# A change to a kernel

A Trainium2 kernel in raw Bass. Each change is traced through the code before it is run; then its result is given, and at the end why.

## The inputs

From the reference program:

~~~python
kernel_name = 'mk_conv_seq_d2_conv_nchw128_r4_f4dc82'
~~~

The reference program's inputs, by name, type and shape:

~~~text
x: float32 [32, 32, 16, 16]
L0_conv_ln1_w: float32 [32]
L0_conv_ln2_w: float32 [32]
L0_conv_dw_w: float32 [16, 1, 3, 3]
L0_conv_dw_b: float32 [16]
L0_conv_qkvl_w: float32 [32, 16, 1, 1]
L0_conv_qkvl_b: float32 [32]
L0_conv_fc1_w: float32 [128, 32, 1, 1]
L0_conv_fc1_b: float32 [128]
L0_conv_pos_w: float32 [128, 1, 3, 3]
L0_conv_pos_b: float32 [128]
L0_conv_fc2_w: float32 [32, 128, 1, 1]
L0_conv_fc2_b: float32 [32]
L1_conv_Wq: float32 [32, 32]
L1_conv_bq: float32 [32]
L1_conv_Wk: float32 [32, 32]
L1_conv_bk: float32 [32]
L1_conv_Wv: float32 [32, 32]
L1_conv_bv: float32 [32]
~~~

## The kernel

This version passes the check below.

~~~python
from contextlib import ExitStack
import concourse.bass as bass
from concourse import mybir
ALU = mybir.AluOpType
ACT = mybir.ActivationFunctionType
F32 = mybir.dt.float32
AX_X = mybir.AxisListType.X
P = 128
C = 32
G = P // C
B = 32
SIDE = 16
NPIX = SIDE * SIDE
HALVES = 2
BH = B // G // HALVES
COLS = BH * NPIX
BANK = 512
NB = COLS // BANK
C2, C4 = C // 2, C // 4
HID = 128
ROW = SIDE + 1
PROWS = (SIDE + 2) * BH + 1
PADDED = PROWS * ROW
INNER = BH * ROW + 1
ROWS = SIDE * BH
PAIRS = BH // 2
CLASSES = 4
POOLED = NPIX // 4
UNITS = BH * G
TILES = HALVES * G
BATCH_ORDER = [0, 2, 1, 3]
LN_EPS = 1e-5
TAPS = [(dy, dx) for dy in (-1, 0, 1) for dx in (-1, 0, 1)]
CENTRE = 4
ATTN_TAP_ORDER = [4, 0, 1, 2, 3, 5, 6, 7, 8]
ATTN_PE_TAPS = 4
ATTN_DVE_TAPS = len(ATTN_TAP_ORDER) - ATTN_PE_TAPS
ATTN_STEPS = NB * ATTN_PE_TAPS
MLP_PE_TAPS = [2, 2, 2, 2, 3, 3, 3, 4]
def mlp_tap_order():
    order, tail = [], []
    for i in range(TILES):
        own = [(i, tap) for tap in range(MLP_PE_TAPS[i], 9)]
        lead = own[:len(own) // 2]
        for j in range(max(len(tail), len(lead))):
            order += tail[j:j + 1] + lead[j:j + 1]
        tail = own[len(own) // 2:]
    return order + tail
TAP_ORDER = mlp_tap_order()
TAPS_DONE = {at: n + 1 for n, at in enumerate(TAP_ORDER)}
DVE_AT = {"m1": TAPS_DONE[0, 8], "X0": TAPS_DONE[3, 8] + 4, "keys0": TAPS_DONE[3, 8] + 6,
          "values0": TAPS_DONE[3, 8] + 8}
TAPS_AFTER_UNIT = [0, 0, 1, 1, 1, 1, 1, 1, 1, 1, 1, 1, 0, 0, 0, 0]
CONV7_AT = (3, 6)
EXP_PARTS = [range(0, 3), range(3, 9), range(9, UNITS)]
AV_LAG = 9
def columns(sizes):
    at, out = 0, {}
    for name, n in sizes:
        out[name] = (at, at + n)
        at += n
    return out, at
FIRST_COLS, FIRST_N = columns([("centre", P), ("ident", P), ("mean", P), ("ln1_w", 1), ("ln2_w", 1)])
SECOND_COLS, SECOND_N = columns([
    ("attn_w", 9), ("attn_b", 1), ("qk_w", 2 * G * C4),
    ("qk_brow", 2 * G * C4), ("ones", P), ("pool", CLASSES * P), ("keep", P), ("is_v", 1),
    ("attn_taps", ATTN_PE_TAPS * P),
])
THIRD_COLS, THIRD_N = columns([
    ("fc1_w", G * HID), ("fc1_b", 1), ("mlp_taps", P * 9), ("pos_w", 9), ("pos_b", 1),
    ("fc2_w", C), ("fc2_b", 1), ("wq", P), ("wk", P), ("wv", P), ("bq", 1), ("bk", 1), ("bv", P),
    ("minus_own", G),
])
def build(nc, x_in, first_in, second_in, third_in, out):
    with ExitStack() as ctx:
        def sb(name, shape):
            return ctx.enter_context(nc.sbuf_tensor(name, shape, F32))
        def sem(name):
            return ctx.enter_context(nc.semaphore(name))
        def half_sems(name):
            return [sem(f"{name}{H}") for H in range(HALVES)]
        ps = ctx.enter_context(nc.psum_tensor("ps", [P, 8, BANK], F32))
        x = sb("x", [P, HALVES, COLS])
        first = sb("first", [P, FIRST_N])
        second = sb("second", [P, SECOND_N])
        third = sb("third", [P, THIRD_N])
        padded = sb("padded", [P, HALVES * (1 + G), PADDED])
        acc = sb("acc", [P, TILES, COLS])
        eps_col = sb("eps_col", [P, 1])
        qk_tok = sb("qk_tok", [P, HALVES, PAIRS * CLASSES * 2 * G * C4])
        kf = sb("kf", [P, HALVES, PAIRS, P])
        qf = sb("qf", [P, HALVES, PAIRS, G * C4])
        att = sb("att", [P, HALVES, BH, C4])
        att_max = sb("att_max", [P, HALVES, BH])
        att_sum = sb("att_sum", [P, HALVES, BH])
        att_inv = sb("att_inv", [P, HALVES, BH])
        att_blocks = sb("att_blocks", [P, HALVES, BH, P])
        mix_w = sb("mix_w", [P, HALVES, BH, P])
        res1 = sb("res1", [P, HALVES, COLS])
        skip = sb("skip", [P, HALVES, COLS])
        m = sb("m", [P, HALVES, COLS])
        X = sb("X", [P, HALVES, COLS])
        v_tok = sb("v_tok", [P, HALVES * BH, 2, G, C])
        prob = sb("prob", [P, 2, G, 2, NPIX])
        k_bias = sb("k_bias", [P, G])
        smin = sb("smin", [P, HALVES * UNITS, 2])
        psum_row = sb("psum_row", [P, HALVES * BH, 2, G])
        inv_row = sb("inv_row", [P, HALVES * BH, 2, G])
        y_out = sb("y_out", [P, HALVES * BH, NPIX])
        def attn_acc(H):
            return acc[:, G * H, :]
        def squares(H):
            return acc[:, G * H + 1, :]
        def rstd(H):
            return acc[:, G * H + 2, :]
        def norm_parity(H):
            return acc[:, G * H + 3, :].rearrange("p (k n) -> p k n", k=CLASSES)
        def k_split(H):
            lo = HALVES + G * H
            return padded[:, lo:lo + G, :].rearrange("p n c -> p (n c)")[:, 0:G * COLS].rearrange(
                "p (g c) -> p g c", g=G)
        def c1(name):
            return first[:, FIRST_COLS[name][0]:FIRST_COLS[name][1]]
        def c2(name):
            return second[:, SECOND_COLS[name][0]:SECOND_COLS[name][1]]
        def c3(name):
            return third[:, THIRD_COLS[name][0]:THIRD_COLS[name][1]]
        def big(H):
            return ps[:, 4 * H:4 * H + NB, :]
        def conv_banks(H):
            return ps[:, 4 * H + NB:4 * H + 2 * NB, :]
        def small(H, which):
            return ps[:, 4 * H + NB + which, :]
        def flat(banks):
            return banks.rearrange("p n c -> p (n c)")
        def tap_view(buf, tap, bank=None):
            dy, dx = TAPS[tap]
            off = INNER + dy * BH * ROW + dx
            n = ROWS if bank is None else ROWS // NB
            off += 0 if bank is None else bank * n * ROW
            return padded[:, buf, off:off + n * ROW].rearrange("p (r s) -> p r s", s=ROW)[:, :, 0:SIDE]
        def rows(ap):
            return ap.rearrange("p (r s) -> p r s", s=SIDE)
        def by_batch(ap):
            return ap.rearrange("p (y b s) -> p b y s", b=BH, s=SIDE)
        def score_bank(H, u):
            return u % 3 if H == 0 else (4, 5, 6, 0, 1, 2)[u % 6]
        SCORES_AHEAD = (3, 6)
        def av_bank(H, b):
            return 3 if H == 0 else (7, 3)[b % 2]
        x_loaded = half_sems("x_loaded")
        first_loaded, second_loaded, third_loaded = sem("first_loaded"), sem("second_loaded"), sem("third_loaded")
        eps_set, attn_border_zeroed, kf_zeroed, blocks_zeroed, mlp_border_zeroed = (
            sem("eps_set"), sem("attn_border_zeroed"), sem("kf_zeroed"), sem("blocks_zeroed"),
            sem("mlp_border_zeroed"))
        centred, squared, var_ready, log_ready, rstd_ready, normed = (
            half_sems("centred"), half_sems("squared"), half_sems("var_ready"), half_sems("log_ready"),
            half_sems("rstd_ready"), half_sems("normed"))
        parity_split, qk_proj, qk_gelu, k_pooled, q_pooled, q_scaled = (
            half_sems("parity_split"), half_sems("qk_proj"), half_sems("qk_gelu"), half_sems("k_pooled"),
            half_sems("q_pooled"), half_sems("q_scaled"))
        att_scores, att_exp_in, att_exp, att_placed, att_turned, mix_ready = (
            half_sems("att_scores"), half_sems("att_exp_in"), half_sems("att_exp"), half_sems("att_placed"),
            half_sems("att_turned"), half_sems("mix_ready"))
        attn_conv_pe, attn_gelu, mixed, res1_ready = (
            half_sems("attn_conv_pe"), half_sems("attn_gelu"), half_sems("mixed"), half_sems("res1_ready"))
        attn_sum, skip_ready = half_sems("attn_sum"), half_sems("skip_ready")
        fc1_done, hid_gelu, conv_pe, conv_sum, conv_gelu = (
            sem("fc1_done"), sem("hid_gelu"), sem("conv_pe"), sem("conv_sum"), sem("conv_gelu"))
        fc2_done, X_ready = half_sems("fc2_done"), half_sems("X_ready")
        q_proj, q_ready, k_proj, k_low_ready, k_ready, v_proj, v_ready = (
            half_sems("q_proj"), half_sems("q_ready"), half_sems("k_proj"), half_sems("k_low_ready"),
            half_sems("k_ready"), half_sems("v_proj"), half_sems("v_ready"))
        k_bias_ready = sem("k_bias_ready")
        scores_done, min_ready, exp_done, v_scaled, av_done, y_ready, stored = (
            sem("scores_done"), sem("min_ready"), sem("exp_done"), sem("v_scaled"), sem("av_done"),
            sem("y_ready"), sem("stored"))
        dve_chain = sem("dve_chain")
        block = ctx.enter_context(nc.Block())
        @block.sync
        def _(sp):
            for H in range(HALVES):
                sp.dma_start(x[:, H, :], x_in[:, H * COLS:(H + 1) * COLS]).then_inc(x_loaded[H], 16)
            sp.dma_start(second[:, :], second_in).then_inc(second_loaded, 16)
            sp.dma_start(third[:, :], third_in).then_inc(third_loaded, 16)
            for beta in range(HALVES * BH):
                sp.wait_ge(y_ready, beta + 1)
                sp.dma_start(out[:, beta * NPIX:(beta + 1) * NPIX], y_out[:, beta, :]).then_inc(stored, 16)
            sp.wait_ge(stored, 16 * HALVES * BH)
        @block.gpsimd
        def _(pool):
            def zero_border(lo, hi, zeroed):
                tiles = padded[:, lo:hi, :]
                last_rows = (PROWS - 1 - BH) * ROW
                pool.memset(tiles[:, :, 0:BH * ROW], 0.0).then_inc(zeroed, 1)
                pool.memset(tiles[:, :, last_rows:PADDED], 0.0).then_inc(zeroed, 1)
                pool.memset(tiles[:, :, BH * ROW:last_rows].rearrange("p n (r s) -> p n r s", s=ROW)[:, :, :, 0:1],
                            0.0).then_inc(zeroed, 1)
            pool.memset(eps_col[:, :], LN_EPS).then_inc(eps_set, 1)
            zero_border(0, HALVES, attn_border_zeroed)
            pool.memset(kf[:, :, :, :], 0.0).then_inc(kf_zeroed, 1)
            pool.memset(att_blocks[:, :, :, :], 0.0).then_inc(blocks_zeroed, 1)
            zero_border(HALVES, HALVES + TILES, mlp_border_zeroed)
            pool.wait_ge(third_loaded, 16)
            for H in range(HALVES):
                pool.wait_ge(res1_ready[H], 1)
                pool.tensor_scalar(skip[:, H, :].rearrange("p (b y s) -> p b y s", b=BH, s=SIDE),
                                   by_batch(res1[:, H, :]), c3("fc2_b"), None, ALU.add).then_inc(skip_ready[H], 1)
        @block.tensor
        def _(pe):
            def centre(ln, H, src):
                for n in range(NB):
                    last = pe.matmul(big(H)[:, n, :], c1("centre"), src[:, H, n * BANK:(n + 1) * BANK],
                                     start=True, stop=True)
                last.then_inc(centred[H], 1)
            def variance(ln, H):
                pe.wait_ge(squared[H], ln + 1)
                for n in range(NB):
                    last = pe.matmul(big(H)[:, n, :], c1("mean"), squares(H)[:, n * BANK:(n + 1) * BANK],
                                     start=True, stop=True)
                last.then_inc(var_ready[H], 1)
            def qk(H):
                pe.wait_ge(parity_split[H], 1)
                pe.matmul(small(H, 0), c2("ones")[0:1, :],
                          c2("qk_brow")[0:1, :].unsqueeze(1).to_broadcast([1, PAIRS * CLASSES, 2 * G * C4]),
                          start=True, stop=False)
                for pair in range(PAIRS):
                    for cl in range(CLASSES):
                        at = (pair * CLASSES + cl) * 2 * G * C4
                        last = pe.matmul(small(H, 0)[:, at:at + 2 * G * C4],
                                         norm_parity(H)[:, cl, pair * P:(pair + 1) * P],
                                         c2("qk_w"), start=False, stop=(pair, cl) == (PAIRS - 1, CLASSES - 1))
                last.then_inc(qk_proj[H], 1)
            def attn_conv(H, first_step, last_step):
                pe.wait_ge(normed[H], 1)
                for step in range(first_step, last_step):
                    n, i = step // ATTN_PE_TAPS, step % ATTN_PE_TAPS
                    last = pe.matmul(big(H)[:, n, :], c2("attn_taps")[:, i * P:(i + 1) * P],
                                     tap_view(H, ATTN_TAP_ORDER[i], n), start=i == 0, stop=i == ATTN_PE_TAPS - 1)
                if last_step == ATTN_STEPS:
                    last.then_inc(attn_conv_pe[H], 1)
            def pool_queries(H):
                pe.wait_ge(qk_gelu[H], 1)
                q_cols = qk_tok[:, H, :].rearrange("p (a k w d) -> p a k w d", a=PAIRS, k=CLASSES, w=2)
                for cl in range(CLASSES):
                    last = pe.matmul(small(H, 1)[:, 64:64 + PAIRS * G * C4], c2("pool")[:, cl * P:(cl + 1) * P],
                                     q_cols[:, :, cl, 0, :], start=cl == 0, stop=cl == CLASSES - 1)
                last.then_inc(q_pooled[H], 1)
            def channel_scores(H):
                pe.wait_ge(k_pooled[H], 1)
                pe.wait_ge(q_scaled[H], 1)
                for b in BATCH_ORDER:
                    pair, half = b // 2, b % 2
                    lo = POOLED * half
                    last = pe.matmul(small(H, half)[:, 128 + pair * G * C4:128 + (pair + 1) * G * C4],
                                     kf[lo:lo + POOLED, H, pair, :], qf[lo:lo + POOLED, H, pair, :],
                                     start=True, stop=True)
                last.then_inc(att_scores[H], 1)
            def turn(H):
                pe.wait_ge(att_placed[H], 1)
                for b in range(BH):
                    last = pe.transpose(small(H, 0)[:, b * P:(b + 1) * P], att_blocks[:, H, b, :], c1("ident"))
                last.then_inc(att_turned[H], 1)
            def mix(H):
                pe.wait_ge(mix_ready[H], 1)
                pe.wait_ge(attn_gelu[H], 1)
                for s, b in enumerate(BATCH_ORDER):
                    at = b * NPIX
                    last = pe.matmul(big(H)[:, at // BANK, at % BANK:at % BANK + NPIX], mix_w[:, H, s, :],
                                     by_batch(attn_acc(H))[:, b, :, :], start=True, stop=True)
                last.then_inc(mixed[H], 1)
            def centre2(H):
                pe.wait_ge(res1_ready[H], 1)
                centre(1, H, res1)
            def fc1(i):
                H, g = i // G, i % G
                if g == 0:
                    pe.wait_ge(normed[H], 2)
                else:
                    pe.wait_ge(hid_gelu, i)
                w = c3("fc1_w")[:, g * HID:(g + 1) * HID]
                for n in range(NB):
                    last = pe.matmul(big(H)[:, n, :], w, m[:, H, n * BANK:(n + 1) * BANK], start=True, stop=True)
                last.then_inc(fc1_done, 1)
            def conv(i, banks=range(NB)):
                H, g = i // G, i % G
                pe.wait_ge(hid_gelu, i + 1)
                if g >= 1:
                    pe.wait_ge(conv_sum, TAPS_DONE[i - 1, MLP_PE_TAPS[i - 1]])
                for n in banks:
                    for tap in range(MLP_PE_TAPS[i]):
                        last = pe.matmul(conv_banks(H)[:, n, :], c3("mlp_taps")[:, tap * P:(tap + 1) * P],
                                         tap_view(HALVES + i, tap, n), start=tap == 0,
                                         stop=tap == MLP_PE_TAPS[i] - 1)
                if banks[-1] == NB - 1:
                    last.then_inc(conv_pe, 1)
            def fc2(H):
                pe.wait_ge(conv_gelu, G * (H + 1))
                for n in range(NB):
                    for part in range(2):
                        for g in range(G):
                            i = G * H + g
                            h = padded[:, HALVES + i, INNER:INNER + ROWS * ROW].rearrange(
                                "p (y b s) -> p b y s", b=BH, s=ROW)[:, :, :, 0:SIDE]
                            rhs = (h, by_batch(acc[:, i, :]))[part][:, 2 * n:2 * n + 2, :, :]
                            last = pe.matmul(big(H)[C * g:C * (g + 1), n, :], c3("fc2_w"), rhs,
                                             start=part == 0, stop=part == 1)
                last.then_inc(fc2_done[H], 1)
            def channel_proj(name, done, H, banks):
                for n in range(NB):
                    last = pe.matmul(banks[:, n, :], c3(name), X[:, H, n * BANK:(n + 1) * BANK],
                                     start=True, stop=True)
                last.then_inc(done[H], 1)
            def queries_and_keys(H):
                pe.wait_ge(X_ready[H], 1)
                channel_proj("wq", q_proj, H, big(H))
                channel_proj("wk", k_proj, H, conv_banks(H))
            def values(H):
                if H == 0:
                    pe.wait_ge(q_ready[0], 1)
                else:
                    pe.wait_ge(exp_done, UNITS)
                for b in range(BH):
                    for jt in range(2):
                        at = (2 * b + jt) * P
                        last = pe.matmul(ps[:, at // BANK, at % BANK:at % BANK + P],
                                         X[:, H, at:at + P], c3("wv"),
                                         start=True, stop=True)
                last.then_inc(v_proj[H], 1)
            def scores(H, u):
                b, g = u // G, u % G
                ahead = SCORES_AHEAD[H]
                if u == 0:
                    pe.wait_ge(q_ready[H], 1)
                    pe.wait_ge(k_ready[H], 1)
                    if H == 0:
                        pe.wait_ge(v_ready[0], 1)
                if H == 1 and u == 3:
                    pe.wait_ge(v_ready[1], 1)
                if u >= ahead:
                    pe.wait_ge(exp_done, UNITS * H + u - ahead + 1)
                for jt in range(2):
                    at = b * NPIX + jt * P
                    last = pe.matmul(ps[:, score_bank(H, u), jt * NPIX:(jt + 1) * NPIX],
                                     k_split(H)[:, g, at:at + P], m[:, H, b * NPIX:(b + 1) * NPIX],
                                     start=True, stop=True)
                last.then_inc(scores_done, 1)
            def weighted_values(H, b):
                beta = BH * H + b
                pe.wait_ge(v_scaled, beta + 1)
                if beta > 0 and (H, b) != (1, 0):
                    pe.wait_ge(y_ready, beta if H == 0 else max(BH, beta - 1))
                for jt in range(2):
                    for g in range(G):
                        last = pe.matmul(ps[C * g:C * (g + 1), av_bank(H, b), 0:NPIX], v_tok[:, beta, jt, g, :],
                                         prob[:, beta % 2, g, jt, :], start=jt == 0, stop=jt == 1)
                last.then_inc(av_done, 1)
            pe.wait_ge(first_loaded, 16)
            for H in range(HALVES):
                pe.wait_ge(x_loaded[H], 16)
                centre(0, H, x)
                variance(0, H)
            pe.wait_ge(second_loaded, 16)
            pe.wait_ge(attn_border_zeroed, 3)
            attn_conv(0, 0, 2)
            qk(0)
            attn_conv(0, 2, 4)
            pool_queries(0)
            attn_conv(0, 4, 5)
            pe.wait_ge(kf_zeroed, 1)
            channel_scores(0)
            attn_conv(0, 5, ATTN_STEPS)
            qk(1)
            pe.wait_ge(blocks_zeroed, 1)
            turn(0)
            attn_conv(1, 0, 2)
            pool_queries(1)
            attn_conv(1, 2, 3)
            mix(0)
            attn_conv(1, 3, 6)
            channel_scores(1)
            centre2(0)
            attn_conv(1, 6, ATTN_STEPS)
            variance(1, 0)
            turn(1)
            pe.wait_ge(third_loaded, 16)
            pe.wait_ge(mlp_border_zeroed, 3)
            mix(1)
            fc1(0)
            centre2(1)
            conv(0)
            variance(1, 1)
            fc1(1)
            fc1(2)
            conv(1)
            fc1(3)
            conv(2)
            fc1(4)
            conv(3)
            fc1(5)
            conv(4)
            fc1(6)
            conv(5)
            fc2(0)
            queries_and_keys(0)
            conv(6, range(0, 1))
            values(0)
            conv(6, range(1, NB))
            fc1(7)
            for u in range(UNITS):
                scores(0, u)
                if u == CONV7_AT[0]:
                    conv(7, range(0, 1))
                if u == CONV7_AT[1]:
                    conv(7, range(1, NB))
                if u >= 6 and u % G == 2:
                    weighted_values(0, (u - 6) // G)
            weighted_values(0, BH - 1)
            fc2(1)
            queries_and_keys(1)
            values(1)
            for u in range(UNITS):
                scores(1, u)
                if u >= AV_LAG and (u - AV_LAG) % G == 0:
                    weighted_values(1, (u - AV_LAG) // G)
            for b in range((UNITS - 1 - AV_LAG) // G + 1, BH):
                weighted_values(1, b)
        @block.scalar
        def _(act):
            def square(ln, H):
                act.wait_ge(centred[H], ln + 1)
                act.activation(squares(H), flat(big(H)), ACT.Square).then_inc(squared[H], 1)
            def inverse_root(ln, H):
                act.wait_ge(var_ready[H], ln + 1)
                act.activation(rstd(H), flat(big(H)), ACT.Ln, bias=eps_col[:, :]).then_inc(log_ready[H], 1)
                act.wait_ge(log_ready[H], ln + 1)
                act.activation(rstd(H), rstd(H), ACT.Exp, scale=-0.5).then_inc(rstd_ready[H], 1)
            def split_parities(H):
                act.wait_ge(normed[H], 1)
                whole = padded[:, H, INNER:INNER + ROWS * ROW].rearrange("p (y b s) -> p b y s", b=BH, s=ROW)
                for cl in range(CLASSES):
                    last = act.activation(
                        norm_parity(H)[:, cl, :].rearrange("p (b i j) -> p b i j", b=BH, j=SIDE // 2),
                        whole[:, :, cl // 2::2, cl % 2:SIDE:2], ACT.Copy)
                last.then_inc(parity_split[H], 1)
            def qk_act(H):
                act.wait_ge(qk_proj[H], 1)
                act.activation(qk_tok[:, H, :], small(H, 0), ACT.Gelu).then_inc(qk_gelu[H], 1)
            def scale_queries(H):
                act.wait_ge(q_pooled[H], 1)
                act.activation(qf[:, H, :, :].rearrange("p a d -> p (a d)"),
                               small(H, 1)[:, 64:64 + PAIRS * G * C4], ACT.Copy, scale=1.0 / 9.0
                               ).then_inc(q_scaled[H], 1)
            def channel_exp(H):
                act.wait_ge(att_exp_in[H], 1)
                act.activation(att[:, H, :, :], att[:, H, :, :], ACT.Exp).then_inc(att_exp[H], 1)
            def attn_act(H):
                act.wait_ge(second_loaded, 16)
                act.wait_ge(attn_sum[H], ATTN_DVE_TAPS + 1)
                act.activation(attn_acc(H), attn_acc(H), ACT.Gelu, bias=c2("attn_b")).then_inc(attn_gelu[H], 1)
            def hidden(i):
                act.wait_ge(fc1_done, i + 1)
                act.activation(tap_view(HALVES + i, CENTRE), rows(flat(big(i // G))),
                               ACT.Gelu, bias=c3("fc1_b")).then_inc(hid_gelu, 1)
            def conv_act(i):
                act.wait_ge(conv_sum, TAPS_DONE[i, 8])
                act.activation(acc[:, i, :], acc[:, i, :], ACT.Gelu, bias=c3("pos_b")).then_inc(conv_gelu, 1)
            def queries(H):
                act.wait_ge(q_proj[H], 1)
                act.activation(m[:, H, :], flat(big(H)), ACT.Identity, bias=c3("bq")).then_inc(q_ready[H], 1)
            def high_keys(H):
                act.wait_ge(k_bias_ready, 1)
                act.wait_ge(k_low_ready[H], 1)
                for g in range(2, G):
                    last = act.activation(k_split(H)[:, g, :], flat(conv_banks(H)),
                                          ACT.Identity, scale=c3("minus_own")[:, g:g + 1], bias=k_bias[:, g:g + 1])
                last.then_inc(k_ready[H], 1)
            def pixel_exp(H, units):
                for u in units:
                    b, g = u // G, u % G
                    beta, unit = BH * H + b, UNITS * H + u
                    act.wait_ge(min_ready, unit + 1)
                    if g == 0 and beta >= 2:
                        act.wait_ge(av_done, beta - 1)
                    for jt in range(2):
                        last = act.activation(prob[:, beta % 2, g, jt, :],
                                              ps[:, score_bank(H, u), jt * NPIX:(jt + 1) * NPIX],
                                              ACT.Exp, scale=-1.0, bias=smin[:, unit, jt:jt + 1],
                                              accum_out=psum_row[:, beta, jt, g:g + 1])
                    last.then_inc(exp_done, 1)
            act.dma_start(first[:, :], first_in).then_inc(first_loaded, 16)
            act.preload_act_table_set("natural_log_exp_and_others")
            act.wait_ge(eps_set, 1)
            square(0, 0)
            inverse_root(0, 0)
            square(0, 1)
            split_parities(0)
            inverse_root(0, 1)
            split_parities(1)
            act.preload_act_table_set("gelu_and_others")
            qk_act(0)
            scale_queries(0)
            act.preload_act_table_set("natural_log_exp_and_others")
            channel_exp(0)
            act.preload_act_table_set("gelu_and_others")
            qk_act(1)
            attn_act(0)
            scale_queries(1)
            act.preload_act_table_set("natural_log_exp_and_others")
            channel_exp(1)
            square(1, 0)
            inverse_root(1, 0)
            act.preload_act_table_set("gelu_and_others")
            attn_act(1)
            act.wait_ge(third_loaded, 16)
            hidden(0)
            square(1, 1)
            act.preload_act_table_set("natural_log_exp_and_others")
            inverse_root(1, 1)
            act.preload_act_table_set("gelu_and_others")
            hidden(1)
            hidden(2)
            conv_act(0)
            hidden(3)
            hidden(4)
            conv_act(1)
            hidden(5)
            conv_act(2)
            hidden(6)
            conv_act(3)
            queries(0)
            high_keys(0)
            hidden(7)
            for i, units in enumerate(EXP_PARTS):
                conv_act(G + i)
                act.preload_act_table_set("natural_log_exp_and_others")
                pixel_exp(0, units)
                act.preload_act_table_set("gelu_and_others")
            conv_act(TILES - 1)
            act.preload_act_table_set("natural_log_exp_and_others")
            queries(1)
            high_keys(1)
            pixel_exp(1, range(UNITS))
        @block.vector
        def _(dve):
            count = [0]
            def link(ins):
                count[0] += 1
                ins.then_inc(dve_chain, 1)
                dve.wait_ge(dve_chain, count[0])
            def attn_taps(H, js):
                for j in js:
                    tap = ATTN_TAP_ORDER[ATTN_PE_TAPS + j]
                    w = c2("attn_w")[:, tap:tap + 1]
                    if j == 0:
                        dve.wait_ge(normed[H], 1)
                        dve.tensor_scalar(rows(attn_acc(H)), tap_view(H, tap), w, None, ALU.mult
                                          ).then_inc(attn_sum[H], 1)
                    else:
                        dve.wait_ge(attn_sum[H], j)
                        dve.scalar_tensor_tensor(out=rows(attn_acc(H)), in0=tap_view(H, tap), scalar=w,
                                                 in1=rows(attn_acc(H)), op0=ALU.mult, op1=ALU.add
                                                 ).then_inc(attn_sum[H], 1)
            def add_pe_taps(H):
                dve.wait_ge(attn_conv_pe[H], 1)
                dve.wait_ge(attn_sum[H], ATTN_DVE_TAPS)
                dve.tensor_tensor(attn_acc(H), attn_acc(H), flat(big(H)), ALU.add).then_inc(attn_sum[H], 1)
            def pool_keys(H):
                dve.wait_ge(qk_gelu[H], 1)
                k_cols = qk_tok[:, H, :].rearrange("p (a k w g d) -> p a w g d k", a=PAIRS, k=CLASSES, w=2, g=G)
                for pair in range(PAIRS):
                    ins = dve.tensor_reduce(
                        kf[:, H, pair, :].rearrange("p (g s) -> p g s", g=G)[:, :, C - C4:C],
                        k_cols[:, pair, 1, :, :, :], AX_X, ALU.max)
                ins.then_inc(k_pooled[H], 1)
            def softmax_in(H):
                dve.wait_ge(att_scores[H], 1)
                blocks = conv_banks(H)[:, :, 128:128 + PAIRS * G * C4].rearrange(
                    "p h (a g d) -> p h a g d", a=PAIRS, g=G)
                for g in range(G):
                    ins = dve.tensor_copy(
                        att[C * g:C * (g + 1), H, :, :].rearrange("p (h a) d -> p h a d", h=2),
                        blocks[C * g:C * (g + 1), :, :, g, :])
                link(ins)
                link(dve.tensor_reduce(att_max[:, H, :], att[:, H, :, :], AX_X, ALU.max))
                dve.tensor_tensor(att[:, H, :, :], att[:, H, :, :],
                                  att_max[:, H, :].unsqueeze(2).to_broadcast([P, BH, C4]), ALU.subtract
                                  ).then_inc(att_exp_in[H], 1)
            def softmax_out(H):
                dve.wait_ge(att_exp[H], 1)
                link(dve.tensor_reduce(att_sum[:, H, :], att[:, H, :, :], AX_X, ALU.add))
                link(dve.reciprocal(att_inv[:, H, :], att_sum[:, H, :]))
                link(dve.tensor_scalar(att_inv[:, H, :], att_inv[:, H, :], c2("is_v"), None, ALU.mult))
                for g in range(G):
                    sl = slice(C * g, C * (g + 1))
                    ins = dve.tensor_tensor(att_blocks[sl, H, :, C * (g + 1) - C4:C * (g + 1)], att[sl, H, :, :],
                                            att_inv[sl, H, :].unsqueeze(2).to_broadcast([C, BH, C4]), ALU.mult)
                ins.then_inc(att_placed[H], 1)
            def mix_weights(H):
                dve.wait_ge(att_turned[H], 1)
                dve.tensor_tensor(mix_w[:, H, :, :], small(H, 0).rearrange("p (b c) -> p b c", b=BH),
                                  c2("keep").unsqueeze(1).to_broadcast([P, BH, P]), ALU.add
                                  ).then_inc(mix_ready[H], 1)
            def residual(H):
                dve.wait_ge(mixed[H], 1)
                dve.tensor_tensor(by_batch(res1[:, H, :]),
                                  big(H).rearrange("p n (b y s) -> p (n b) y s", y=SIDE, s=SIDE),
                                  by_batch(x[:, H, :]), ALU.add).then_inc(res1_ready[H], 1)
            def normalise(H):
                dve.wait_ge(rstd_ready[H], 2)
                dve.wait_ge(res1_ready[H], 1)
                dve.scalar_tensor_tensor(out=m[:, H, :], in0=res1[:, H, :], scalar=c1("ln2_w"),
                                         in1=rstd(H), op0=ALU.mult, op1=ALU.mult).then_inc(normed[H], 1)
            def conv_taps(first_step, last_step):
                for i, tap in TAP_ORDER[first_step:last_step]:
                    if tap == MLP_PE_TAPS[i]:
                        dve.wait_ge(conv_pe, i + 1)
                        so_far = flat(conv_banks(i // G))
                    else:
                        dve.wait_ge(conv_sum, TAPS_DONE[i, tap - 1])
                        so_far = acc[:, i, :]
                    dve.scalar_tensor_tensor(out=rows(acc[:, i, :]), in0=tap_view(HALVES + i, tap),
                                             scalar=c3("pos_w")[:, tap:tap + 1], in1=rows(so_far),
                                             op0=ALU.mult, op1=ALU.add).then_inc(conv_sum, 1)
            def finish_block(H):
                dve.wait_ge(fc2_done[H], 1)
                dve.wait_ge(skip_ready[H], 1)
                dve.tensor_tensor(X[:, H, :], flat(big(H)), skip[:, H, :], ALU.add).then_inc(X_ready[H], 1)
            def keys(H):
                dve.wait_ge(k_proj[H], 1)
                for g in range(2):
                    ins = dve.tensor_scalar(k_split(H)[:, g, :], flat(conv_banks(H)),
                                            c3("bk"), c3("minus_own")[:, g:g + 1], ALU.add, ALU.mult)
                ins.then_inc(k_low_ready[H], 1)
            def values(H):
                dve.wait_ge(v_proj[H], 1)
                dve.tensor_tensor(v_tok[:, H * BH:(H + 1) * BH, :, :, :].rearrange("p b j g c -> p (b j) (g c)"),
                                  ps[:, 0:NB, :].rearrange("p n (t c) -> p (n t) c", c=P),
                                  c3("bv").unsqueeze(1).to_broadcast([P, 2 * BH, P]), ALU.add
                                  ).then_inc(v_ready[H], 1)
            def minima(H, u):
                unit = UNITS * H + u
                dve.wait_ge(scores_done, unit + 1)
                dve.tensor_reduce(smin[:, unit, :],
                                  ps[:, score_bank(H, u), :].rearrange("p (t i) -> p t i", t=2),
                                  AX_X, ALU.min).then_inc(min_ready, 1)
            def scale_values(H, b):
                beta = BH * H + b
                dve.wait_ge(exp_done, G * (beta + 1))
                dve.wait_ge(v_ready[H], 1)
                link(dve.reciprocal(inv_row[:, beta, :, :], psum_row[:, beta, :, :]))
                v = v_tok[:, beta, :, :, :].rearrange("p j g c -> p (j g) c")
                dve.tensor_tensor(v, v, inv_row[:, beta, :, :].rearrange("p j g -> p (j g)").unsqueeze(2)
                                  .to_broadcast([P, 2 * G, C]), ALU.mult).then_inc(v_scaled, 1)
            def finish(H, b):
                beta = BH * H + b
                dve.wait_ge(av_done, beta + 1)
                dve.tensor_tensor(y_out[:, beta, :], ps[:, av_bank(H, b), 0:NPIX],
                                  X[:, H, b * NPIX:(b + 1) * NPIX], ALU.add).then_inc(y_ready, 1)
            def normalise_input(H):
                dve.wait_ge(x_loaded[H], 16)
                dve.wait_ge(first_loaded, 16)
                dve.wait_ge(rstd_ready[H], 1)
                dve.scalar_tensor_tensor(out=tap_view(H, CENTRE), in0=rows(x[:, H, :]), scalar=c1("ln1_w"),
                                         in1=rows(rstd(H)), op0=ALU.mult, op1=ALU.mult
                                         ).then_inc(normed[H], 1)
            normalise_input(0)
            dve.wait_ge(second_loaded, 16)
            dve.wait_ge(attn_border_zeroed, 3)
            attn_taps(0, range(0, 2))
            normalise_input(1)
            attn_taps(0, range(2, ATTN_DVE_TAPS))
            dve.wait_ge(kf_zeroed, 1)
            pool_keys(0)
            attn_taps(1, range(0, 1))
            softmax_in(0)
            attn_taps(1, range(1, 2))
            dve.wait_ge(blocks_zeroed, 1)
            softmax_out(0)
            attn_taps(1, range(2, 3))
            mix_weights(0)
            add_pe_taps(0)
            pool_keys(1)
            attn_taps(1, range(3, ATTN_DVE_TAPS))
            residual(0)
            softmax_in(1)
            softmax_out(1)
            add_pe_taps(1)
            mix_weights(1)
            normalise(0)
            residual(1)
            dve.wait_ge(third_loaded, 16)
            dve.wait_ge(mlp_border_zeroed, 3)
            dve.tensor_scalar(k_bias[:, :], c3("minus_own"), c3("bk"), None, ALU.mult).then_inc(k_bias_ready, 1)
            conv_taps(0, DVE_AT["m1"])
            normalise(1)
            conv_taps(DVE_AT["m1"], DVE_AT["X0"])
            finish_block(0)
            conv_taps(DVE_AT["X0"], DVE_AT["keys0"])
            keys(0)
            conv_taps(DVE_AT["keys0"], DVE_AT["values0"])
            values(0)
            at = DVE_AT["values0"]
            for u in range(UNITS):
                minima(0, u)
                if u >= 5 and u % G == 1:
                    scale_values(0, u // G - 1)
                if u >= 8 and u % G == 0:
                    finish(0, u // G - 2)
                conv_taps(at, at + TAPS_AFTER_UNIT[u])
                at += TAPS_AFTER_UNIT[u]
            conv_taps(at, at + 2)
            at += 2
            scale_values(0, BH - 1)
            finish(0, BH - 2)
            conv_taps(at, len(TAP_ORDER))
            finish(0, BH - 1)
            finish_block(1)
            keys(1)
            values(1)
            for u in range(UNITS):
                minima(1, u)
                if u >= 6 and u % G == 2:
                    scale_values(1, (u - 6) // G)
                if u >= 11 and u % G == 3:
                    finish(1, (u - 11) // G)
            scale_values(1, BH - 1)
            finish(1, BH - 2)
            finish(1, BH - 1)
def kernel(x, L0_conv_ln1_w, L0_conv_ln2_w, L0_conv_dw_w, L0_conv_dw_b, L0_conv_qkvl_w, L0_conv_qkvl_b,
           L0_conv_fc1_w, L0_conv_fc1_b, L0_conv_pos_w, L0_conv_pos_b, L0_conv_fc2_w, L0_conv_fc2_b,
           L1_conv_Wq, L1_conv_bq, L1_conv_Wk, L1_conv_bk, L1_conv_Wv, L1_conv_bv):
    import numpy as np
    import concourse.bacc as bacc
    from concourse.bass_utils import run_bass_kernel_spmd
    f = np.float32
    def arr(a):
        return np.asarray(a)
    def tiled(a):
        return np.tile(arr(a).reshape(-1, 1), (G, 1))
    def blocks(w):
        w = arr(w)
        out = np.zeros((P, P), f)
        for g in range(G):
            out[C * g:C * (g + 1), C * g:C * (g + 1)] = w
        return out
    def diagonal(v):
        out = np.zeros((len(v), len(v)), f)
        out[np.arange(len(v)), np.arange(len(v))] = v
        return out
    slot = np.arange(P) % C
    centre = blocks(np.eye(C, dtype=f) - f(1) / f(C))
    ident = np.eye(P, dtype=f)
    mean = blocks(np.full((C, C), f(1) / f(C)))
    side2 = SIDE // 2
    pool = np.zeros((P, CLASSES, P), f)
    for cl in range(CLASSES):
        for half in range(2):
            for i in range(side2):
                for j in range(side2):
                    for a in ((i,) if cl // 2 == 0 else (i - 1, i)):
                        for b in ((j,) if cl % 2 == 0 else (j - 1, j)):
                            if a >= 0 and b >= 0:
                                pool[half * POOLED + a * side2 + b, cl, half * POOLED + i * side2 + j] = 1
    keep = diagonal((slot < C - C4).astype(f))
    is_v = (slot >= C - C4).astype(f).reshape(P, 1)
    minus_own = np.where(np.arange(P)[:, None] // C == np.arange(G)[None, :], f(-1), f(0)).astype(f)
    ones = np.zeros((P, P), f)
    ones[0] = 1
    dw = arr(L0_conv_dw_w).reshape(C2, 9)
    wall = arr(L0_conv_qkvl_w).reshape(4, C4, C2)
    ball = arr(L0_conv_qkvl_b).reshape(4, C4)
    taps = []
    for tap in ATTN_TAP_ORDER[:ATTN_PE_TAPS]:
        w = np.zeros((C, C), f)
        w[:C2, :C2] = diagonal(dw[:, tap])
        if tap == CENTRE:
            w[C2:, C2:C2 + C4] = wall[3].T
            w[C2:, C2 + C4:] = wall[2].T
        taps.append(blocks(w))
    attn_w = np.zeros((C, 9), f)
    attn_w[:C2] = dw
    attn_b = np.concatenate([arr(L0_conv_dw_b), ball[3], ball[2]])
    qk_w = np.zeros((P, 2, G, C4), f)
    qk_brow = np.zeros((P, 2, G, C4), f)
    for g in range(G):
        for which in range(2):
            qk_w[C * g + C2:C * (g + 1), which, g] = wall[which].T
            qk_brow[0, which, g] = ball[which]
    fc1 = arr(L0_conv_fc1_w).reshape(HID, C).T
    fc1_w = np.zeros((P, G, HID), f)
    for g in range(G):
        fc1_w[C * g:C * (g + 1), g] = fc1
    pos = arr(L0_conv_pos_w).reshape(HID, 9)
    def side_by_side(cols, n, **parts):
        out = np.zeros((P, n), f)
        for name, (a, b) in cols.items():
            out[:, a:b] = parts[name].reshape(P, b - a)
        return out
    first = side_by_side(FIRST_COLS, FIRST_N, centre=centre, ident=ident, mean=mean,
                         ln1_w=tiled(L0_conv_ln1_w), ln2_w=tiled(L0_conv_ln2_w))
    second = side_by_side(SECOND_COLS, SECOND_N, attn_taps=np.concatenate(taps, 1), attn_w=np.tile(attn_w, (G, 1)),
                          attn_b=tiled(attn_b), qk_w=qk_w, qk_brow=qk_brow, ones=ones, pool=pool, keep=keep,
                          is_v=is_v)
    third = side_by_side(THIRD_COLS, THIRD_N, fc1_w=fc1_w, fc1_b=arr(L0_conv_fc1_b),
                         mlp_taps=np.concatenate([diagonal(pos[:, t]) for t in range(9)], 1), pos_w=pos,
                         pos_b=arr(L0_conv_pos_b), fc2_w=arr(L0_conv_fc2_w).reshape(C, HID).T,
                         fc2_b=tiled(L0_conv_fc2_b), wq=blocks(arr(L1_conv_Wq).T), wk=blocks(arr(L1_conv_Wk).T),
                         wv=blocks(arr(L1_conv_Wv).T), bq=tiled(L1_conv_bq), bk=tiled(L1_conv_bk),
                         bv=np.broadcast_to(np.tile(arr(L1_conv_bv), G), (P, P)),
                         minus_own=minus_own)
    xs = arr(x).reshape(G, HALVES, BH, C, SIDE, SIDE).transpose(0, 3, 1, 4, 2, 5).reshape(P, HALVES * COLS)
    nc = bacc.Bacc("TRN2", target_bir_lowering=False, num_devices=1)
    arrays = {"x_in": np.ascontiguousarray(xs), "first_in": first, "second_in": second, "third_in": third}
    args = [nc.dram_tensor(n, a.shape, F32, kind="ExternalInput").ap() for n, a in arrays.items()]
    args.append(nc.dram_tensor("y", (P, HALVES * COLS), F32, kind="ExternalOutput").ap())
    build(nc, *args)
    r = run_bass_kernel_spmd(nc, [arrays], core_ids=[0])
    y = np.asarray(r.results[0]["y"]).reshape(G, C, HALVES, BH, SIDE, SIDE)
    return y.transpose(0, 2, 3, 1, 4, 5).reshape(B, C, SIDE, SIDE)
~~~

## The check

Each version is built for the chip and then run in the instruction-level simulator with its race detector on. The run must end, and the outputs must be finite and agree with the reference within bounds. A version can fail by a data race, a semaphore race, a deadlock, NaN or inf, wrong values, a read of memory that it has not written, or a refusal by the build. The simulator fills memory that was never written with NaN and refuses most reads of bytes that still belong to an earlier tile. The race detector takes semaphore waits and drains, with what follows from them, as order. Queue order serves between TensorE's matmuls and transposes, except in the row-tile case below; on another engine it does not order a compute instruction's write after an earlier compute instruction's read, whatever the distance. It also counts as data races, when nothing orders them, two engines on one PSUM bank and 32-partition quadrant, reads included; two matmuls from different row tiles of one tiling mode into one bank and quadrant; and two Pool instructions in which different Q7 cores both read or both write the same 16 partitions, the cores being counted from each operand's start partition. A wait on an engine's compute instruction covers its earlier compute instructions. Most reads of SBUF or PSUM bytes last written under another tensor's name are refused, padding included.

## Change 1, to the kernel above

~~~diff
--- before.py
+++ after.py
@@ -36,7 +36,7 @@
 ATTN_PE_TAPS = 4
 ATTN_DVE_TAPS = len(ATTN_TAP_ORDER) - ATTN_PE_TAPS
 ATTN_STEPS = NB * ATTN_PE_TAPS
-MLP_PE_TAPS = [2, 2, 2, 2, 3, 3, 3, 4]
+MLP_PE_TAPS = [2, 2, 2, 3, 2, 3, 3, 5]
 def mlp_tap_order():
     order, tail = [], []
     for i in range(TILES):
~~~

### Trace

1. The diff has one hunk, `MLP_PE_TAPS`: tile 3 goes 2→3, tile 4 goes 3→2, tile 7 goes 4→5. It touches the tap ranges in `conv(i)` (PSUM `conv_banks`, `conv_pe`), the first DVE tap in `conv_taps`, and everything derived from the list: `TAP_ORDER`, `TAPS_DONE`, `DVE_AT`, and the `conv_sum` thresholds. `TAPS_AFTER_UNIT` and `EXP_PARTS` stay literal. No shapes change.

2. PE operands. `conv(7)` now uses taps 0..4 of `c3("mlp_taps")`, which is `P * 9` wide, so five slices fit. The accumulation still opens at `tap == 0` and closes at `MLP_PE_TAPS[i] - 1`. On DVE, `if tap == MLP_PE_TAPS[i]` takes tap 5 for tile 7, 3 for tile 3 and 2 for tile 4, so each tile still sums nine taps. The arithmetic holds.

3. The order by hand, before. DVE taps per tile are 7,7,7,7,6,6,6,5, 51 in all. Tile 0 leads with 3, then come rounds of 7, 7, 7, so 24 steps are placed after tile 3's lead. The next round is 4 tail + 3 lead, so `TAPS_DONE[3, 8]` = 31. Then [4,8] = 36, [5,8] = 42, [6,8] = 48, [7,8] = 51. `values0` = 31 + 8 = 39.

4. The order by hand, after. Taps per tile are 7,7,7,6,7,6,6,4, 50 in all. Tile 3 has lead 3,4,5 and tail 6,7,8, and again 24 steps are placed after its lead. The round of tile 4 is (3,6),(4,2),(3,7),(4,3),(3,8),(4,4): [3,8] = 29, round ends at 30. Then (4,5),(5,3),(4,6),(5,4),(4,7),(5,5),(4,8): [4,8] = 37. Then (5,6),(6,3),(5,7),(6,4),(5,8),(6,5): [5,8] = 42, end 43. Then (6,6),(7,5),(6,7),(7,6),(6,8): [6,8] = 48. Last (7,7),(7,8): 50. `DVE_AT` becomes m1 = 10, X0 = 33, keys0 = 35, values0 = 37.

5. Does the stretch up to `values(0)` still run? `finish_block(0)` comes after step 33 and needs `fc2_done[0]`. `fc2(0)` needs `conv_gelu` 4, hence `conv_act(3)` at `conv_sum` 29, already behind. Step 32, (5,3), needs `conv_pe` 6; `conv(5)` is issued before `fc2(0)` and waits for `TAPS_DONE[4, 2]` = 26. `conv(6)` waits for `TAPS_DONE[5, 3]` = 32. `conv_act(4)` needs 37, reached before `values(0)`. This stretch closes. The key banks 2 and 3 are rewritten only after `X_ready`, which follows tile 3's read of them on DVE.

6. Does the score loop still feed ScalarE in time? ScalarE runs `conv_act(G + i)` ahead of each `pixel_exp(0, units)`: `conv_act(4)`, units 0..2, `conv_act(5)`, units 3..8. So the exponential of unit 3 needs `conv_act(5)`, which does `act.wait_ge(conv_sum, TAPS_DONE[i, 8])` with value 42.

7. DVE from `at = DVE_AT["values0"]` = 37: units 0 and 1 add nothing; after unit 2 step 38, unit 3 step 39, unit 4 step 40. At u = 5, after `minima(0, 5)`, the condition `u >= 5 and u % G == 1` calls `scale_values(0, 0)`, whose `dve.wait_ge(exp_done, G * (beta + 1))` asks for 4. Step 41 would follow only after it, and step 42 only after unit 6.

8. What is `exp_done` then? Units 0..2 give 3. The fourth increment is unit 3, queued on ScalarE behind `conv_act(5)`, which waits for `conv_sum` 42 while DVE stands at 40. No other engine increments `conv_sum`. DVE waits for ScalarE and ScalarE for DVE. Before the change, `at` began at 39, so step 42 ran after unit 4, ahead of the same wait.

9. Would PE break the cycle? `scores(0, 5)` waits for `exp_done` 3 and runs; `scores(0, 6)` waits for 4 and stops too. A second cycle lies behind: `conv_act(6)` needs 48, reached only after unit 15, while `scores(0, 12)` needs `exp_done` 10, which lies behind `conv_act(6)`.

10. Is anything met earlier? The hand-overs of `conv_banks` from one tile to the next within a half up to that point are covered by the recomputed `TAPS_DONE` waits, and `conv_sum` is incremented by DVE alone along one queue. No race was found in the prefix. The circular wait of steps 7 and 8 depends on no timing, so the forecast is that the run stops at u = 5 of half 0 with DVE, ScalarE and PE waiting for ever.

Verdict before the run: it deadlocks (chance of passing: 2 in 100).

### Result

The version deadlocked.

~~~text
DeadlockException: Deadlock detected!
simulate(): machine quiescent with 26 timeline(s) still parked — deadlock:
  Core 0: ACT waits for DVE, DVE waits for ACT.
  Core 0: ACT is stuck at I-638 (Activation, ker
~~~

## Trying a fix

Steps 7 and 8 found it: the message's ACT and DVE wait on each other, at `conv_sum` 42 and `exp_done` 4; the rest is cut. `values0` fell from 39 to 37, so raising its offset restores both missing steps and also breaks step 9's second cycle.

~~~diff
--- before.py
+++ after.py
@@ -50,5 +50,5 @@
 TAPS_DONE = {at: n + 1 for n, at in enumerate(TAP_ORDER)}
 DVE_AT = {"m1": TAPS_DONE[0, 8], "X0": TAPS_DONE[3, 8] + 4, "keys0": TAPS_DONE[3, 8] + 6,
-          "values0": TAPS_DONE[3, 8] + 8}
+          "values0": TAPS_DONE[3, 8] + 10}
 TAPS_AFTER_UNIT = [0, 0, 1, 1, 1, 1, 1, 1, 1, 1, 1, 1, 0, 0, 0, 0]
 CONV7_AT = (3, 6)
~~~

`values0` becomes 39 again. Step 42 then follows unit 4 and step 48 follows unit 10, ahead of both circular waits. Step 39, (6,3), now precedes `values(0)` and needs `conv_pe` 7, which PE reaches without DVE's values. The loop ends at 49; the next slice holds only step 50 and the last is empty. The earlier `X0` and `keys0` remain a small risk, though `fc2(0)` needs only step 29. Chance of passing: 94 in 100.

The patched version passed the check.

The run confirms that raising the `values0` offset removes both circular waits and leaves no race or wrong value in the simulator; the patched version was not run on a chip. The patch cures the fault and keeps the whole changed list. Steps 38 and 39 again run ahead of DVE's `values(0)`, as in the original, so they no longer overlap the score loop. More taps after units 0 to 4 in `TAPS_AFTER_UNIT` is another place to mend.

## Why change 1 failed

The rule, from the code, is that a semaphore wait never ends when its missing increment is queued behind a wait that depends on it. A chip would hang too: the debugging page of the Trainium skill lists unsatisfiable semaphore waits as a cause of hangs. Before the change these lines were protected by the gap of 3 between `values0` and `TAPS_DONE[5, 8]`, which the three taps after units 2 to 4 fill.

The trace in hindsight. The forecast of a deadlock was right, and steps 7 and 8 decided it. The printed message confirms ACT and DVE; its visible part does not mention PE, which the code shows stopping at `scores(0, 6)`.

The second cycle of step 9 was never reached by a run. It follows from the code: with `values0` at 37, the taps after units 0 to 14 reach only 47, one short of the 48 wanted. In the patched version, 39 plus nine taps reaches 48 after unit 10, so that cycle is absent as well.

To carry over. When a list that generates a cross-engine order changes while literal interleaving tables stay, recompute each semaphore threshold and check that the producer queue reaches it before any wait of its own that can end only once that threshold is passed, be it directly or through a third engine.
